# A change to a kernel

A Trainium2 kernel in Tile. Each change is traced through the code before it is run; then its result is given, and at the end why.

## The inputs

From the reference program:

~~~python
kernel_name = 'mk_perceiver_d2_seqx_r4_c8f04e'
~~~

The reference program's inputs, by name, type and shape:

~~~text
x: float32 [2, 256, 256]
ctx_1024: float32 [2, 4096, 256]
mask_1x1xSxS2_ik0: int32 [1, 1, 256, 4096]
L0_attn_W_DQ: float32 [256, 32]
L0_attn_b_DQ: float32 [32]
L0_attn_W_UQ: float32 [32, 1024]
L0_attn_b_UQ: float32 [1024]
L0_attn_W_DKV: float32 [256, 32]
L0_attn_b_DKV: float32 [32]
L0_attn_W_UK: float32 [32, 1024]
L0_attn_b_UK: float32 [1024]
L0_attn_W_UV: float32 [32, 1024]
L0_attn_b_UV: float32 [1024]
L0_attn_W_QR: float32 [32, 256]
L0_attn_b_QR: float32 [256]
L0_attn_W_KR: float32 [256, 32]
L0_attn_b_KR: float32 [32]
L0_attn_W_O: float32 [1024, 256]
L0_attn_b_O: float32 [256]
L0_ffn_gate_w: float32 [8, 256]
L0_ffn_we_gate: float32 [8, 256, 688]
L0_ffn_we_up: float32 [8, 256, 688]
L0_ffn_we_down: float32 [8, 688, 256]
L0_ffn_sw_gate: float32 [256, 688]
L0_ffn_sw_up: float32 [256, 688]
L0_ffn_sw_down: float32 [688, 256]
L1_xattn_w_out: float32 [256, 256]
L1_xattn_b_out: float32 [256]
L1_attn_Wq: float32 [256, 256]
L1_attn_bq: float32 [256]
L1_attn_Wk: float32 [256, 256]
L1_attn_bk: float32 [256]
L1_attn_Wv: float32 [256, 256]
L1_attn_bv: float32 [256]
L1_ffn_sim_matrix: float32 [256, 16]
L1_ffn_gates: float32 [16]
L1_ffn_q_proj: float32 [16, 256, 64]
L1_ffn_k_proj: float32 [16, 256, 64]
L1_ffn_v_proj: float32 [16, 256, 64]
L1_ffn_o_proj: float32 [16, 64, 256]
~~~

## The kernel

This version passes the check below. Parts that the changes do not touch are left out, as marked.

~~~python
import math
from contextlib import ExitStack
import concourse.bass as bass
import concourse.tile as tile
from concourse import mybir
from concourse.masks import make_identity
from concourse._compat import with_exitstack
F32 = mybir.dt.float32
BF16 = mybir.dt.bfloat16
I32 = mybir.dt.int32
AF = mybir.ActivationFunctionType
ALU = mybir.AluOpType
AX = mybir.AxisListType
PSUM = bass.MemoryType.PSUM
P = 128
B, S, D = 2, 256, 256
NT = 4
S2 = 4096
NKC = S2 // P
NEG = -1e20
@with_exitstack
def tile_perceiver(ctx: ExitStack, tc: tile.TileContext, t):
    nc = tc.nc
    def pool(es, name, bufs, space=None):
        kw = {} if space is None else {"space": space}
        return es.enter_context(tc.tile_pool(name=name, bufs=bufs, **kw))
# ... lines 27 to 30 left out
    def evac(out, in_):
        turn[0] ^= 1
        if turn[0]:
            nc.vector.tensor_copy(out, in_)
        else:
            nc.scalar.copy(out, in_)
    def bcast(ap, n):
        return ap.unsqueeze(len(ap.shape)).to_broadcast(list(ap.shape) + [n])
    x = cst.tile([P, NT, D], F32, name="x")
    xn = cst.tile([P, NT, D], F32, name="xn")
    xnT = cst.tile([P, 2, NT * P], F32, name="xnT")
    nc.sync.dma_start(x, t["x"].rearrange("b (q p) d -> p (b q) d", p=P))
    V = big.tile([P, B * NKC, 16 * 17 + 16], F32, name="V")
# ... lines 44 to 47 left out
    ident = cst.tile([P, P], F32, name="ident")
    make_identity(nc, ident)
    identb = cst.tile([P, P], BF16, name="identb")
    nc.vector.tensor_copy(identb, ident)
    eps = cst.tile([P, 1], F32, name="eps")
    nc.gpsimd.memset(eps, 1e-5)
    ones = cst.tile([P, P], F32, name="ones")
    nc.gpsimd.memset(ones, 1.0)
    upper = cst.tile([P, P], F32, name="upper")
# ... lines 57 to 60 left out
    falling = cst.tile([P, 16], F32, name="falling")
    nc.gpsimd.iota(falling, pattern=[[-1, 16]], base=16, channel_multiplier=0, allow_small_or_imprecise_dtypes=True)
    stack = cst.tile([P, 32], F32, name="stack")
    for g in range(4):
        nc.gpsimd.tensor_copy(stack[32 * g : 32 * g + 32, :], ident[32 * g : 32 * g + 32, 32 * g : 32 * g + 32])
    mvc = cst.tile([P, NT, 2], F32, name="mvc")
    mvd = cst.tile([P, NT, 2], F32, name="mvd")
    gw = cst.tile([P, 2, 8], F32, name="gw")
    ready = cst.tile([P, 1], F32, name="ready")
    def get_ready(func):
        tc.keep_in_program_order(nc.scalar.activation(ready, eps, func))
    def layernorm_stats(mv, sm, tt):
        st = sm.tile([P, 6], F32, name="st", bufs=2)
        nc.vector.bn_stats(st, x[:, tt, :])
        nc.vector.bn_aggr(mv[:, tt, :], st)
    def layernorm_T(es, tag, scale_rows=None, mv=None, then=None, between=None, turn=None):
        sm = pool(es, f"ln_{tag}", 1)
        pt, name = turn or (pool(es, f"lnp_{tag}", 2, PSUM), "ps_t")
        if mv is None:
            mv = sm.tile([P, NT, 2], F32, name="mv")
            for tt in range(NT):
                layernorm_stats(mv, sm, tt)
        rstd = sm.tile([P, NT], F32, name="rstd")
        rooted = nc.scalar.activation(rstd, mv[:, :, 1], AF.Sqrt, bias=eps)
        if then is not None:
            get_ready(then)
        nc.vector.reciprocal(rstd, rstd)
        if scale_rows is not None:
            nc.vector.tensor_mul(
                rstd.rearrange("p (b q) -> p b q", q=2), rstd.rearrange("p (b q) -> p b q", q=2),
                scale_rows.unsqueeze(1).to_broadcast([P, 2, 2]),
            )
        for tt in range(NT):
            nc.vector.tensor_scalar(
                xn[:, tt, :], x[:, tt, :], mv[:, tt, 0:1], rstd[:, tt : tt + 1],
                op0=ALU.subtract, op1=ALU.mult,
            )
        if between is not None:
            between()
        transpose_tokens(pt, xnT, xn, name)
        return rooted
    def transpose_tokens(pt, dst, src, name="ps_t"):
        for k in range(2):
            ps = pt.tile([P, NT * P], F32, name=name)
            for tt in range(NT):
                nc.tensor.transpose(
                    ps[:, tt * P : (tt + 1) * P], src[:, tt, k * P : (k + 1) * P], ident
                )
            evac(dst[:, k, :], ps)
    def chosen_two(sm, vals, n, tag, far):
        rank = falling[:, 0:n].unsqueeze(1).to_broadcast([P, NT, n])
        top = sm.tile([P, NT], F32, name=f"top{tag}")
        both = sm.tile([P, 2, NT, n], F32, name=f"sel{tag}")
        sel = [both[:, i] for i in range(2)]
        rest = sm.tile([P, NT, n], F32, name=f"rest{tag}")
        for i, v in enumerate((vals, rest)):
            s = sel[i]
            nc.vector.reduce_max(top, v, axis=AX.X)
            nc.vector.tensor_tensor(s, v, bcast(top, n), ALU.is_equal)
            nc.vector.tensor_tensor(s, s, rank, ALU.mult)
            nc.vector.reduce_max(top, s, axis=AX.X)
            nc.vector.tensor_tensor(s, s, bcast(top, n), ALU.is_equal)
            if i == 0:
                nc.vector.scalar_tensor_tensor(rest, s, -far, vals, op0=ALU.mult, op1=ALU.add)
        return both
    maskN = big.tile([P, 2, S2], BF16, name="maskN")
    maskA = big.tile([P, 8, S], BF16, name="maskA")
    maskM = big.tile([P, 24, S], I32, name="maskM")
    anyq = big.tile([P, 2], F32, name="anyq")
    anyb = big.tile([P, S], BF16, name="anyb")
    def step_tiles(s):
        return (2 - 2 * (s % 2), 3 - 2 * (s % 2)), s // 2
    added_tiles = sorted(step_tiles(s)[0][0] * 8 + 2 * step_tiles(s)[1] for s in (1, 3, 5, 7))
    by_vector = [step_tiles(6)[0][0] * 8 + 2 * step_tiles(6)[1]]
    ADDED = {kt: 2 * n for n, kt in enumerate(added_tiles)}
    KEPT = {kt: 2 * n for n, kt in enumerate(k for k in range(0, NKC, 2) if k not in ADDED)}
    TILES, ALWAYS = 15, 9
    dr = pool(ctx, "dram", 1, bass.MemoryType.DRAM)
    xnd = dr.tile([NT * P, D], F32, name="xnd")
    eod = dr.tile([TILES * P, D], F32, name="eod")
    onesd = dr.tile([8, P], F32, name="onesd")
    zerosd = dr.tile([4, 64], F32, name="zerosd")
    maxd = dr.tile([32, S], F32, name="maxd")
    nc.scalar.dma_start(onesd, ones[0:8, :])
    pad = cst.tile([P, 2, 32], F32, name="pad")
# ... lines 146 to 149 left out
    with ExitStack() as es:
# ... lines 151 to 153 left out
        FB = 1024
        def load_ctx(e, fb):
            ct = ctp.tile([P, 2, FB], F32, name="ct")
            nc.sync.dma_start(
                ct, t["ctxT"][e].rearrange("(k p) f -> p k f", p=P)[:, :, fb * FB : (fb + 1) * FB]
            )
            n0 = e * NKC + fb * (FB // P)
            cn = ctp.tile([P, FB // P, D], F32, name="cn")
            nc.sync.dma_start(
                cn,
                t["ctx"][e, fb * FB : (fb + 1) * FB, :].rearrange("(n p) d -> p n d", p=P),
# ... lines 165 to 172 left out
        pp = pool(es, "ph", 3, PSUM)
        pa = pool(es, "pacc", 2, PSUM)
        w1 = wm.tile([P, 2, 2, 97], F32, name="w1")
        nc.vector.memset(w1, 0.0)
        b1 = wm.tile([97, 2], F32, name="b1")
        nc.vector.memset(b1, 0.0)
        for j, at, n in ((0, 0, "DQ"), (0, 64, "DQ"), (1, 0, "DKV"), (1, 64, "KR")):
# ... lines 180 to 186 left out
        wO = wt.tile([P, 8, D], F32, name="wO")
        nc.gpsimd.dma_start(wO, t["L0_attn_W_O"].rearrange("(h p) c -> p h c", p=P))
        wup = wt.tile([33, 3, 1024], F32, name="wup")
        for j, n in enumerate(("UQ", "UK", "UV")):
            nc.gpsimd.dma_start(wup[0:32, j, :], t[f"L0_attn_W_{n}"])
            nc.gpsimd.dma_start(wup[32:33, j, :], t[f"L0_attn_b_{n}"].unsqueeze(0))
        wqr = wt.tile([33, 256], F32, name="wqr")
        nc.gpsimd.dma_start(wqr[0:32, :], t["L0_attn_W_QR"])
        nc.gpsimd.dma_start(wqr[32:33, :], t["L0_attn_b_QR"].unsqueeze(0))
        up = wt.tile([P, 3, 8, 64], F32, name="up")
# ... lines 197 to 201 left out
        M = wm.tile([96, 8, 64], F32, name="M")
        nc.vector.memset(M, 0.0)
        N4 = wm.tile([P, 2, D], F32, name="N4")
        bO = wm.tile([P, D], F32, name="bO")
        nc.gpsimd.dma_start(bO, t["L0_attn_b_O"].partition_broadcast(P))
        with nc.allow_non_contiguous_dma(reason="small"):
            nc.gpsimd.dma_start(gw, t["gate_wT"].rearrange("(k p) e -> p k e", p=P))
        def factor(j):
            pv = pp.tile([P, 2, D], F32, name="ph").rearrange("p a b -> p (a b)").rearrange("p (h c) -> p h c", c=64)
            for h in range(8):
                nc.tensor.transpose(pv[:, h, 0:33], wup[:, j, h * P : (h + 1) * P], ident[0:33, 0:33])
            nc.scalar.copy(up[:, j, :, 0:33], pv[:, :, 0:33])
        def mla_weights():
            for j in range(1, 3):
                factor(j)
            pm = pp.tile([P, 2, D], F32, name="ph")
# ... lines 218 to 229 left out
            pn = pp.tile([P, 2, D], F32, name="ph")
# ... lines 231 to 237 left out
        def mla_bias():
            pb = pp.tile([P, 2, D], F32, name="ph")
# ... lines 240 to 245 left out
            rows = ctp.tile([P, 2, FB], F32, name="ct")[:, 0, 0:D]
            nc.scalar.copy(rows, pb[:, 0, :])
            pb = pp.tile([P, 2, D], F32, name="ph")
            nc.tensor.matmul(pb[:, 0, :], lhsT=ones, rhs=rows, start=True, stop=True)
            nc.vector.tensor_add(bO, pb[:, 0, :], bO)
        anyp = mp.tile([P, 2, 8], F32, name="anyp")
        def mask_part(i, pp):
            if i < 16:
                qb, c = i // 8, i % 8
                mi = mp.tile([P, 512], I32, name="mi", bufs=2)
                nc.scalar.dma_start(mi, t["mask"][0, 0, qb * P : (qb + 1) * P, c * 512 : (c + 1) * 512])
                dst = maskN[:, qb, c * 512 : (c + 1) * 512]
                nc.vector.tensor_scalar(dst, mi, 0.0, NEG, op0=ALU.is_equal, op1=ALU.mult)
                nc.vector.reduce_max(anyp[:, qb, c : c + 1], dst, axis=AX.X)
            elif i == 16:
                nc.vector.reduce_max(anyq, anyp, axis=AX.X)
                nc.vector.tensor_scalar(anyq, anyq, NEG / 2, None, op0=ALU.is_gt)
                rows = mp.tile([P, 2, P], F32, name="anyrows")
                nc.vector.tensor_copy(rows, bcast(anyq, P))
                pq = pp.tile([P, 2, D], F32, name="ph")
# ... lines 266 to 271 left out
            else:
                kt = 2 * (i - 17)
                mi = mp.tile([P, 512], I32, name="mi", bufs=2)
                v = mi.rearrange("p (n q) -> p n q", q=S)
                nc.scalar.dma_start(v, t["maskT"][kt * P : (kt + 2) * P, :].rearrange("(n p) q -> p n q", p=P))
                rows = anyb.unsqueeze(1).to_broadcast([P, 2, S])
                if kt in ADDED:
                    dst = maskA[:, ADDED[kt] : ADDED[kt] + 2, :]
                    nc.vector.scalar_tensor_tensor(dst, v, 0.0, rows, op0=ALU.is_equal, op1=ALU.mult)
                    nc.vector.tensor_scalar(dst, dst, NEG, None, op0=ALU.mult)
                else:
                    dst = maskM[:, KEPT[kt] : KEPT[kt] + 2, :]
                    nc.vector.scalar_tensor_tensor(dst, v, 0.0, rows, op0=ALU.is_equal, op1=ALU.mult)
                    nc.vector.tensor_scalar(dst, dst, -1.0, 1.0, op0=ALU.mult, op1=ALU.add)
        def columns(s):
            return 17 + min(16, max(0, (3 * (s - 20) + 1) // 2))
        pairs = [(e, fc) for e in range(B) for fc in range(0, NKC, 2)]
        acc = {}
        def second(e, fc, g, cn):
            for j in range(2):
                for qb in range(2):
                    nc.tensor.matmul(
# ... lines 294 to 296 left out
                        start=(fc + j == 0),
                        stop=(fc + j == NKC - 1),
                    )
            if fc + 2 == NKC:
                for qb in range(2):
                    xs = x[:, e * 2 + qb, :]
                    nc.vector.tensor_add(xs, acc[e][qb], xs)
        waiting = None
        for e, fc in pairs:
            fb = fc // 8
            if fc % 8 == 0:
                nxt = (e, fb + 1) if fb + 1 < 4 else (e + 1, 0)
                if nxt[0] < B:
                    cts[nxt] = load_ctx(*nxt)
            if fc == 0:
                acc[e] = [pa.tile([P, D], F32, name=f"acc{qb}") for qb in range(2)]
            ct, cn = cts[(e, fb)]
            ph = pp.tile([P, 2, D], F32, name="ph")
# ... lines 315 to 321 left out
            g = gp.tile([P, 2, D], F32, name="g")
# ... lines 323 to 326 left out
            s = e * 16 + fc // 2
            with tc.issue_after(gelu.ins):
                for i in (s,) if s < 16 else (16,) if s == 19 else range(columns(s), columns(s + 1)):
                    mask_part(i, pp)
        second(*waiting)
        get_ready(AF.Sqrt)
        factor(0)
        layernorm_T(es, "b", then=AF.Exp, between=mla_weights, turn=(pp, "ph"))
        mla_bias()
    with ExitStack() as es:
# ... lines 337 to 342 left out
        scale = 1.0 / math.sqrt(128 + 32)
        cq = wk.tile([P, NT * P], F32, name="cq")
        ck_ = wk.tile([P, NT * P], F32, name="ck_")
        nc.gpsimd.memset(cq[96:128, :], 0.0)
        for j, (dst, m) in enumerate(((ck_, 96), (cq, 97))):
            jj = 1 - j
            pc = p_sc.tile([P, 512], F32, name="sc")
# ... lines 350 to 354 left out
        ckv = wk.tile([P, NT, 32], F32, name="ckv")
        G = wk.tile([P, 4, NT * P], F32, name="G")
        def keys_of(p):
            pg = p_sc.tile([P, 512], F32, name="sc")
            for j in range(2):
                nc.tensor.matmul(
                    pg[64 * j : 64 * j + 64, :], lhsT=M[:, 2 * p + j, :], rhs=ck_[0:96, :], start=True, stop=True
                )
            nc.vector.tensor_scalar_mul(G[:, p, :], pg, scale)
        def tokens_of_latents():
            pk = p_j.tile([P, D], F32, name="pj")[:, 0:P].rearrange("p (n c) -> p n c", c=32)
            for tt in range(NT):
                nc.tensor.transpose(pk[:, tt, :], ck_[0:32, tt * P : (tt + 1) * P], ident[0:32, 0:32])
            nc.vector.tensor_copy(ckv, pk)
        def scores(b, p):
            scs = [p_sc.tile([P, 2, S], F32, name="sc") for _ in range(2)]
# ... lines 371 to 378 left out
            for j in range(2):
                sc = scs[j]
                mx = wk2.tile([P, 2], F32, name="mx", bufs=4)
                nc.vector.tensor_reduce(mx, sc, axis=AX.X, op=ALU.max, negate=True)
                pr = wk2.tile([P, 2, S], F32, name="pr", bufs=6)
                den = wk2.tile([P, 2], F32, name="den", bufs=4)
# ... lines 385 to 393 left out
        uT = wk.tile([P, B, 2, S], F32, name="uT")
        def turned_probs(prs):
            prTs = []
            for j in range(2):
                pT = p_t.tile([P, 2, S], F32, name="pT")
# ... lines 399 to 403 left out
                prT = wk2.tile([P, 2, S], F32, name="prT", bufs=8)
# ... lines 405 to 407 left out
        def values(b, grp, prTs):
            pu = p_u.tile([P, S], F32, name="pu")
            for kb in range(2):
                for j in (3, 0, 1, 2):
                    nc.tensor.matmul(
                        pu[32 * j : 32 * j + 32, :], lhsT=ckv[:, 2 * b + kb, :], rhs=prTs[j][:, kb, :],
                        start=(kb == 0), stop=(kb == 1),
                    )
            nc.vector.tensor_copy(uT[:, b, grp, :], pu)
        def project_out(b):
            for qb in range(2):
                tt = b * 2 + qb
                px = p_j.tile([P, D], F32, name="pj")
                for grp in range(2):
                    nc.tensor.matmul(
                        px, lhsT=uT[:, b, grp, qb * P : (qb + 1) * P], rhs=N4[:, grp, :],
                        start=(grp == 0), stop=(grp == 1),
                    )
                nc.vector.tensor_add(x[:, tt, :], px, x[:, tt, :])
                layernorm_stats(mvc, wk, tt)
# ... lines 428 to 432 left out
        def finish_pair(b, p, prs):
            prTs, turned = turned_probs(prs)
            four.extend(prTs)
            if p % 2:
                with tc.issue_after(turned.ins):
                    values(b, p // 2, four)
                four.clear()
                if p == 3:
                    project_out(b)
# ... lines 442 to 454 left out
    with ExitStack() as es:
        wp = pool(es, "moe_w", 2)
        DF = 688
        NC6 = 6
        size = [P] * 5 + [DF - 5 * P]
        def load_expert(e, into=None):
# ... lines 461 to 466 left out
            wg, wu, wd = into or (
                wp.tile([P, 2, DF], F32, name="wg"), wp.tile([P, 2, DF], F32, name="wu"),
                wp.tile([P, NC6, D], F32, name="wd"),
# ... lines 470 to 479 left out
        sm = pool(es, "moe_s", 1)
# ... lines 481 to 483 left out
        steps = sm.tile([P, 4], F32, name="steps")
        nc.gpsimd.iota(steps, pattern=[[P, 4]], base=0, channel_multiplier=0, allow_small_or_imprecise_dtypes=True)
        place = sm.tile([P, P], F32, name="place")
        nc.gpsimd.iota(place, pattern=[[1, P]], base=1, channel_multiplier=0, allow_small_or_imprecise_dtypes=True)
        tiles = sm.tile([P, TILES], F32, name="tiles")
        nc.gpsimd.iota(tiles, pattern=[[1, TILES]], base=0, channel_multiplier=0, allow_small_or_imprecise_dtypes=True)
        token = sm.tile([P, NT], F32, name="token")
        nc.gpsimd.iota(token, pattern=[[P, NT]], base=0, channel_multiplier=1, allow_small_or_imprecise_dtypes=True)
        upto = sm.tile([P, 8, 8], F32, name="upto")
# ... lines 493 to 496 left out
        def token_tile(tt):
            return [xnT[:, k, tt * P : (tt + 1) * P] for k in range(2)]
        def up(xT, w):
            wg, wu, _ = w
            ga = ps.tile([P, 512], F32, name="ga")
            gb = ps.tile([P, 512], F32, name="gb")
            ua = ps.tile([P, 512], F32, name="ua")
# ... lines 504 to 506 left out
            h = hp.tile([P, DF], F32, name="h")
# ... lines 508 to 513 left out
        def turned(h):
            pT = ps.tile([P, 8, P], F32, name="pT")
            for c in range(NC6):
                m = size[c]
                nc.tensor.transpose(pT[0:m, c, :], h[:, c * P : c * P + m], ident)
            hT = hp.tile([P, NC6, P], F32, name="hT")
            nc.scalar.copy(hT[:, 0:4, :], pT[:, 0:4, :])
            nc.vector.tensor_copy(hT[:, 4, :], pT[:, 4, :])
            turned_last[0] = nc.vector.tensor_copy(hT[0 : size[5], 5, :], pT[0 : size[5], 5, :])
            return hT
        def down(hT, w):
            py = ps.tile([P, D], F32, name="py")
            for c in range(NC6):
                m = size[c]
                nc.tensor.matmul(py, lhsT=hT[0:m, c, :], rhs=w[2][0:m, c, :], start=(c == 0), stop=(c == NC6 - 1))
            return py
        def gathered(j, xg=None):
            xg = hp.tile([P, D], F32, name="xg") if xg is None else xg
            nc.gpsimd.indirect_dma_start(
                out=xg, out_offset=None, in_=xnd,
                in_offset=bass.IndirectOffsetOnAxis(ap=slot_token[:, j : j + 1], axis=0),
            )
            return xg
        def slot_tile(xg):
            px = ps2.tile([P, D], F32, name="px")
            for k in range(2):
                nc.tensor.transpose(px[:, k * P : (k + 1) * P], xg[:, k * P : (k + 1) * P], ident)
            xT = hp.tile([P, 2, P], F32, name="xT")
            nc.vector.tensor_copy(xT, px.rearrange("p (k q) -> p k q", k=2))
            return [xT[:, k, :] for k in range(2)]
        def keep(j, py):
            eo = hp.tile([P, D], F32, name="eo")
            nc.scalar.copy(eo, py)
            nc.scalar.dma_start(eod[j * P : (j + 1) * P, :], eo)
        def add_shared(tt, py):
            nc.vector.tensor_add(x[:, tt, :], py, x[:, tt, :])
        pl = ps2.tile([P, D], F32, name="px")[:, 0 : NT * 8].rearrange("p (n e) -> p n e", e=8)
# ... lines 551 to 556 left out
        prob = sm.tile([P, NT, 8], F32, name="prob")
        red = sm.tile([P, NT], F32, name="red")
# ... lines 559 to 564 left out
        two = chosen_two(sm, prob, 8, "moe", 4.0)
        chosen = sm.tile([P, NT, 8], F32, name="chosen")
# ... lines 567 to 569 left out
        pc = ps2.tile([P, D], F32, name="px")[:, 0:64].rearrange("p (a n e) -> p a n e", a=2, e=8)
# ... lines 571 to 573 left out
        before = sm.tile([P, NT + 1, 8], F32, name="before")
# ... lines 575 to 577 left out
        more = sm.tile([P, 8, 4], F32, name="more")
# ... lines 579 to 581 left out
        count = sm.tile([P, 8], F32, name="count")
        nc.vector.reduce_sum(count, more, axis=AX.X)
        sums = sm.tile([P, 8, 8], F32, name="sums")
        nc.vector.tensor_tensor(sums, upto, count.unsqueeze(1).to_broadcast([P, 8, 8]), ALU.mult)
        end = sm.tile([P, 8], F32, name="end")
        nc.vector.reduce_sum(end, sums, axis=AX.X)
        past = sm.tile([1, TILES, 8], F32, name="past")
# ... lines 589 to 591 left out
        which = sm.tile([1, TILES + 1], F32, name="which")
# ... lines 593 to 595 left out
        whichi = sm.tile([1, TILES + 1], I32, name="whichi")
        nc.vector.tensor_copy(whichi, which)
        rank = sm.tile([P, NT, 8], F32, name="rank")
        nc.vector.tensor_add(rank, pc[:, 1], before[:, 0:NT, :])
        part = sm.tile([P, 2, NT, 8], F32, name="part")
        nc.vector.tensor_tensor(part, two, rank.unsqueeze(1).to_broadcast([P, 2, NT, 8]), ALU.mult)
        rk = sm.tile([P, 2, NT], F32, name="rk")
# ... lines 603 to 607 left out
        tl = sm.tile([P, 2, NT], F32, name="tl")
        nc.vector.reduce_sum(tl, part, axis=AX.X)
        over = sm.tile([P, 2, NT, 3], F32, name="over")
# ... lines 611 to 613 left out
        dv = sm.tile([P, 2, NT], F32, name="dv")
# ... lines 615 to 617 left out
        inplace = sm.tile([P, 2, NT, P], F32, name="inplace")
        intile = sm.tile([P, 2, NT, TILES], F32, name="intile")
# ... lines 620 to 628 left out
        pt = ps2.tile([P, D], F32, name="px")[:, 0:TILES]
# ... lines 630 to 635 left out
        slot_token = sm.tile([P, TILES], I32, name="slot_token")
        nc.vector.tensor_copy(slot_token, pt)
        nc.vector.scalar_tensor_tensor(tl, tl, float(P), rk, op0=ALU.mult, op1=ALU.add)
        slot = sm.tile([P, 2, NT], I32, name="slot")
        nc.vector.tensor_scalar_add(slot, tl, -1.0)
        def expert_of(j):
            return nc.values_load(
                whichi[0:1, j : j + 1], engines=[mybir.EngineType.SP], min_val=0, max_val=7,
                skip_runtime_bounds_check_because="a sum of eight comparisons, at most seven by the minimum",
            )
# ... lines 646 to 656 left out
        def rest(j):
            with tc.If(n_tiles > j):
                load_expert(expert_of(j), shared)
                xg = hp.tile([P, D], F32, name="xgr", bufs=1)
                xT = slot_tile(gathered(j, xg))
                keep(j, down(turned(up(xT, shared)), shared))
                if j + 1 < TILES:
                    rest(j + 1)
# ... lines 665 to 671 left out
        G = {}
        for n, u in enumerate(work):
# ... lines 674 to 702 left out
            if u == ("e", 3):
                nc.vector.tensor_tensor(part, two, prob.unsqueeze(1).to_broadcast([P, 2, NT, 8]), ALU.mult)
                cw = sm.tile([P, 2, NT], F32, name="cw")
# ... lines 706 to 710 left out
            if u == ("e", ALWAYS - 1):
                for tt in range(NT):
                    for i in range(2):
                        G[tt, i] = hp.tile([P, D], F32, name="G", bufs=8)
# ... lines 715 to 719 left out
    wh = last.enter_context(tc.tile_pool(name="ha_w", bufs=1, side="right"))
    wq = wh.tile([P, 3, 2, D], F32, name="wq")
    bq = wh.tile([P, 3, 2], F32, name="bq")
    dft = wh.tile([P, 2, D], F32, name="dft")
    gates = wh.tile([P, 16], F32, name="gates")
    sig = wh.tile([P, 16], F32, name="sig")
    with ExitStack() as es:
        kp = pool(es, "xk", 1)
        sm = pool(es, "xa", 2)
        wk = pool(es, "xa1", 1)
        UNITS = [(b, h) for b in range(B) for h in range(16)]
        KEYS = 5
        kbuf = []
        for i in range(KEYS):
            kbuf.append(kp.tile([P, 1024], F32, name=f"keys{i}"))
        def load_keys(u):
            if u >= len(UNITS):
                return
            b, h = UNITS[u]
            for g in range(4):
                nc.sync.dma_start(
                    kbuf[u % KEYS][32 * g : 32 * g + 16, :],
                    t["ctxT"][b, 16 * h : 16 * h + 16, g * 1024 : (g + 1) * 1024],
                )
        def set_ones(i, queues):
            for g in range(4):
                queues[g % len(queues)].dma_start(
                    kbuf[i][32 * g + 16 : 32 * g + 32, :],
                    onesd.rearrange("a b -> (a b)").unsqueeze(0).to_broadcast([16, 1024]),
                )
# ... lines 750 to 752 left out
        wo = wk.tile([P, 2, D], F32, name="wo")
        nc.sync.dma_start(wo, t["w_outT"].rearrange("(k p) c -> p k c", p=P))
        bo = wk.tile([P, D], F32, name="bo")
        nc.gpsimd.dma_start(bo, t["L1_xattn_b_out"].partition_broadcast(P))
        QN = 5
        q0 = wk.tile([P, QN, S], F32, name="q0")
# ... lines 759 to 785 left out
        p_e = pool(es, "xa_e", 3, PSUM)
        p_a = pool(es, "xa_a", 1, PSUM)
        pa = p_a.tile([P, S], F32, name="pav")
        ao = xn
        LEAD = 12
        mxs = {}
        nc.vector.tensor_copy(pad[:, :, 0:16], xn[:, 0:2, 0:16])
        pt = p_e.tile([P, 512], F32, name="pe")[:, 0:S]
# ... lines 794 to 800 left out
        def max_mms(i):
            u, s = divmod(i, 8)
            b, h = UNITS[u]
            qb, c, gp = s // 4, (s // 2) % 2, s % 2
            if s == 3:
                load_keys(u + 2)
                load_queries(u + 2, (nc.sync,))
            if s == 0:
                mxs[u] = sm.tile([P, 2, 4], F32, name="mx", bufs=3)
            pm = p_s.tile([P, 2, 512], F32, name="pm")
            for j in range(2):
                g = 2 * gp + j
                nc.tensor.matmul(
                    pm[:, j, :], lhsT=q0[32 * g : 32 * g + 32, u % QN, qb * P : (qb + 1) * P],
                    rhs=kbuf[u % KEYS][32 * g : 32 * g + 32, c * 512 : (c + 1) * 512], start=True, stop=True,
                )
            junk = sm.tile([P, 2, 512], F32, name="junk", bufs=1)
            view = maskN[:, qb, :].rearrange("p (g c k) -> p g c k", g=4, c=2)[:, 2 * gp : 2 * gp + 2, c, :]
            nc.vector.tensor_tensor_reduce(
                out=junk, in0=pm, in1=view, scale=1.0, scalar=-3.0e38, op0=ALU.add, op1=ALU.max,
                accum_out=mxs[u][:, qb, s % 4 : s % 4 + 1],
            )
        def reduce_max_of(u):
            last_max = nc.vector.tensor_reduce(mneg[:, :, 0], mxs.pop(u), axis=AX.X, op=ALU.max, negate=True)
            rows = sm.tile([P, 2, 32], F32, name="mrows")
            nc.vector.transpose(rows.rearrange("p t i -> p (t i)"), mneg.rearrange("p t i -> p (t i)"))
            nc.sync.dma_start(maxd[u].rearrange("(t n i) -> n t i", t=2, n=4), rows[0:P:32])
            nc.sync.dma_start(q0[16:P:32, u % QN, :], maxd[u].unsqueeze(0).to_broadcast([4, S]))
            return last_max
        mneg = wk.tile([P, 2, 32], F32, name="mneg")
        nc.vector.memset(mneg, 0.0)
        av4 = wk.tile([P, 4, S], F32, name="av4")
        def finish(u):
            nc.scalar.copy(av4[:, u % 4, :], pa)
        def combine_four(u):
            pt = p_e.tile([P, 512], F32, name="pe")[:, 0:S]
            for n in range(4):
                nc.tensor.matmul(pt[32 * n : 32 * n + 32, :], lhsT=stack, rhs=av4[:, n, :], start=True, stop=True)
            avs = sm.tile([P, S], F32, name="avs")
            nc.scalar.copy(avs, pt)
            return avs
        def divide_four(u, avs):
            b, h = UNITS[u - 3]
            pt = p_e.tile([P, 512], F32, name="pe")[:, 0:S]
            for qb in range(2):
                nc.tensor.transpose(pt[:, qb * P : (qb + 1) * P], avs[:, qb * P : (qb + 1) * P], ident)
            ptv = pt.rearrange("p (t n w) -> p t n w", t=2, n=4)
            den = sm.tile([P, 2, 4], F32, name="den4")
            nc.vector.reciprocal(den, ptv[:, :, :, 16])
            return nc.vector.tensor_tensor(
                ao[:, 2 * b : 2 * b + 2, 16 * h : 16 * h + 64].rearrange("p t (n w) -> p t n w", w=16),
                ptv[:, :, :, 0:16], bcast(den, 16), ALU.mult,
            )
        def combine(u):
            b, h = UNITS[u]
            av = av4[:, u % 4, :]
            pt = p_e.tile([P, 512], F32, name="pe")
# ... lines 858 to 862 left out
            den = sm.tile([P, 2], F32, name="den")
            nc.vector.reciprocal(den, ptv[:, :, 16:17].rearrange("p t w -> p (t w)"))
            return nc.vector.tensor_tensor(
                ao[:, 2 * b : 2 * b + 2, 16 * h : 16 * h + 16], ptv[:, :, 0:16], bcast(den, 16), ALU.mult
            )
        held = []
        later = []
        done = summed = divided = None
        n_steps = 8 * len(UNITS)
        for T in range(-LEAD, n_steps + 4):
            i = T + LEAD
            tiles = []
            if 0 <= T < n_steps:
                u, s = divmod(T, 8)
                b, h = UNITS[u]
                gs, tp = step_tiles(s)
                for g in gs:
                    pe = p_e.tile([P, 512], F32, name="pe")
                    kt = g * 8 + 2 * tp
                    added = kt in ADDED
                    if added:
                        nc.tensor.matmul(
                            pe, lhsT=identb, rhs=maskA[:, ADDED[kt] : ADDED[kt] + 2, :].rearrange("p j q -> p (j q)"),
                            start=True, stop=False,
                        )
                    tiles.append((g, kt, pe, added))
            if i < n_steps:
                max_mms(i)
            for kt, e in later:
                mul = nc.vector.scalar_tensor_tensor(
                    e, e, 3.0e38, maskM[:, KEPT[kt] : KEPT[kt] + 2, :], op0=ALU.min, op1=ALU.mult
                )
                if divided is not None:
                    tc.add_manual_dep(
                        mul.ins, divided.ins.name,
                        mybir.DependencyInfo(mybir.DependencyClass.NoSync, mybir.DependencyReason.DATA),
                        reason="order",
                    )
            later = []
            if tiles:
                for j in range(2):
                    for g, kt, pe, added in tiles:
                        k0 = (2 * tp + j) * P
                        nc.tensor.matmul(
                            pe[:, j * S : (j + 1) * S], lhsT=kbuf[u % KEYS][32 * g : 32 * g + 32, k0 : k0 + P],
                            rhs=q0[32 * g : 32 * g + 32, u % QN, :], start=not added, stop=(j == 1 or not added),
                        )
                now = []
                for g, kt, pe, added in tiles:
                    e = sm.tile([P, 2, S], F32, name="e", bufs=10)
                    nc.scalar.activation(e.rearrange("p j q -> p (j q)"), pe, AF.Exp, scale=1.0 / 16.0)
                    if not added:
                        if kt in by_vector or (i >= n_steps and g == gs[0]):
                            later.append((kt, e))
                        else:
                            ei = e.bitcast(I32)
                            nc.gpsimd.tensor_tensor(ei, ei, maskM[:, KEPT[kt] : KEPT[kt] + 2, :], ALU.mult)
                    now.append((kt, e))
                if T == n_steps - 1:
                    tc.keep_in_program_order(nc.scalar.activation(sig, gates, AF.Exp, scale=-1.0))
                    nc.vector.tensor_scalar_add(sig, sig, 1.0)
                    nc.vector.reciprocal(sig, sig)
                    get_ready(AF.Sqrt)
            if summed is not None:
                divided = divide_four(*summed)
                summed = None
            if done is not None and done >= len(UNITS) - 4:
                divided = combine(done)
            elif done is not None and done % 4 == 3:
                summed = (done, combine_four(done))
            done = None
            if len(held) == 3 or (held and not tiles):
                hu, hs, ht = held.pop(0)
                hb, hh = UNITS[hu]
                for j in range(2):
                    for m, (kt, e) in enumerate(ht):
                        n = 2 * j + m
                        nc.tensor.matmul(
                            pa[32 * n : 32 * n + 32, :], lhsT=V[:, hb * NKC + kt + j, 17 * hh : 17 * hh + 32],
# ... lines 942 to 946 left out
            if tiles:
                held.append((u, s, now))
            if i % 8 == 7 and i < n_steps:
                last_max = reduce_max_of(i // 8)
                if i == 7:
                    with tc.issue_after(last_max.ins):
                        for tt in range(NT):
                            nc.vector.tensor_add(x[:, tt, :], x[:, tt, :], bo)
        wqe = wh.tile([P, 3, 2, D], F32, name="wqe")
        wqf = wqe.rearrange("p j m d -> p (j m d)")
        for n0 in (0, 8):
            pm = p_s.tile([P, 2, 512], F32, name="pm")
# ... lines 959 to 965 left out
            nc.vector.tensor_copy(wqf[:, n0 * P : n1 * P], pmf[:, 0 : (n1 - n0) * P])
        if done is not None:
            combine(done)
        transpose_tokens(p_s, xnT, ao, "pm")
        for tt in range(NT):
            po = p_e.tile([P, D], F32, name="pe")
# ... lines 972 to 978 left out
    mvf = wl.tile([P, NT, 2], F32, name="mvf")
    WD = wl.tile([P, 3, 2, D], F32, name="WD")
    bD = wl.tile([P, 3, D], F32, name="bD")
    nc.gpsimd.memset(bD, 0.0)
    with ExitStack() as es:
        p_w = pool(es, "ha_w", 3, PSUM)
        for j in (1, 2, 0):
            pw = p_w.tile([P, 512], F32, name="pw")
# ... lines 987 to 993 left out
        for j in (1, 2, 0):
            pw = p_w.tile([P, 512], F32, name="pw")
# ... lines 996 to 1000 left out
    with ExitStack() as es:
        wk = pool(es, "ha", 1)
        wk2 = pool(es, "ha2", 2)
        idft = wk.tile([P, 2, D], F32, name="idft")
        nc.sync.dma_start(idft, t["idft"].rearrange("(k p) e -> p k e", p=P))
        sim = wl.tile([P, 2, 16], F32, name="sim")
        with nc.allow_non_contiguous_dma(reason="small"):
            nc.sync.dma_start(sim, t["L1_ffn_sim_matrix"].rearrange("(k p) e -> p k e", p=P))
        proj = wl.tile([P, 3, 2, 1024], F32, name="proj")
# ... lines 1010 to 1015 left out
        oproj = wl.tile([P, 8, D], F32, name="oproj")
# ... lines 1017 to 1021 left out
        NR = D // 2 + 1
        def spectrum(j, b):
            pf = ps.tile([P, 2, D], F32, name="pf")
            for tb in range(2):
                tt = 2 * b + tb
                for k in range(2):
                    nc.tensor.matmul(
                        pf[:, tb, :], lhsT=xnT[:, k, tt * P : (tt + 1) * P], rhs=WD[:, j, k, :],
                        start=(k == 0), stop=False,
                    )
                nc.tensor.matmul(pf[:, tb, :], lhsT=ones, rhs=bD[:, j, :], start=False, stop=True)
            return pf
        def magnitudes(eng, sq, tag):
            n = sq.shape[1]
            eng.tensor_tensor(sq[:, :, 1 : NR - 1], sq[:, :, 1 : NR - 1], sq[:, :, NR:D], ALU.add)
            mag = wk2.tile([P, n, NR], F32, name=f"mag{tag}")
            nc.scalar.activation(mag, sq[:, :, 0:NR], AF.Sqrt)
            return mag
        def product_real(out, tmp, a, b_, conj):
            nc.vector.tensor_mul(out[:, :, 0:NR], a[:, :, 0:NR], b_[:, :, 0:NR])
            nc.vector.tensor_mul(tmp, a[:, :, NR:D], b_[:, :, NR:D])
            orr = out[:, :, 1 : NR - 1]
            nc.vector.tensor_tensor(orr, orr, tmp, ALU.add if conj else ALU.subtract)
        def product_imag(out, tmp, a, b_, conj):
            oi = out[:, :, NR:D]
            nc.vector.tensor_mul(oi, a[:, :, NR:D], b_[:, :, 1 : NR - 1])
            nc.vector.tensor_mul(tmp, a[:, :, 1 : NR - 1], b_[:, :, NR:D])
            nc.vector.tensor_tensor(oi, oi, tmp, ALU.subtract if conj else ALU.add)
        xks = {}
        def keys_values(b, fk, fv):
            eng = nc.gpsimd if b else nc.vector
            ks = wk2.tile([P, 2, D], F32, name="ks")
            nc.scalar.copy(ks, fk)
            sq = wk2.tile([P, 4, D], F32, name="sqkv")
            nc.scalar.activation(sq[:, 0:2, :], fk, AF.Square)
            nc.scalar.activation(sq[:, 2:4, :], fv, AF.Square)
            xk = wk2.tile([P, 2, D], F32, name="xk")
            tmp = wk2.tile([P, 2, NR - 2], F32, name="tmp")
            product_real(xk, tmp, fv, ks, False)
            mag = magnitudes(eng, sq, "kv")
            tmp = wk2.tile([P, 2, NR - 2], F32, name="tmp")
# ... lines 1063 to 1070 left out
        def query_magnitudes(fq):
            sq = wk2.tile([P, 2, D], F32, name="sqq")
            nc.scalar.activation(sq, fq, AF.Square)
            mag = magnitudes(nc.gpsimd, sq, "q")
            nc.gpsimd.tensor_scalar_add(mag, mag, 1e-8)
            return mag
        def query_units(fq, mag):
            qn = wk2.tile([P, 2, D], F32, name="qn")
            nc.vector.reciprocal(mag, mag)
            nc.vector.tensor_mul(qn[:, :, 0:NR], fq[:, :, 0:NR], mag)
            nc.vector.tensor_mul(qn[:, :, NR:D], fq[:, :, NR:D], mag[:, :, 1 : NR - 1])
            return qn
        def running_sum(b):
            pc = ps2.tile([P, 2, D], F32, name="pc")
            nc.tensor.matmul(pc[:, 0, :], lhsT=upper, rhs=xks[b][:, 0, :], start=True, stop=True)
            nc.tensor.matmul(pc[:, 1, :], lhsT=ones, rhs=xks[b][:, 0, :], start=True, stop=False)
            nc.tensor.matmul(pc[:, 1, :], lhsT=upper, rhs=xks[b][:, 1, :], start=False, stop=True)
            return pc
        def back(b, pc, qn):
            z = wk2.tile([P, 2, D], F32, name="z")
            tmp = wk2.tile([P, 2, NR - 2], F32, name="tmp")
            product_real(z, tmp, pc, qn, True)
            tmp = wk2.tile([P, 2, NR - 2], F32, name="tmp")
            product_imag(z, tmp, pc, qn, True)
            pt = ps.tile([P, 2, S], F32, name="pf")
# ... lines 1096 to 1098 left out
            zT = wk2.tile([P, 2, S], F32, name="zT")
            nc.scalar.copy(zT, pt)
            po = ps.tile([P, 2, D], F32, name="pf")
# ... lines 1102 to 1121 left out
        sims = wl.tile([P, 2, 16], F32, name="sims")
# ... lines 1123 to 1126 left out
        pg = ps.tile([P, 2, D], F32, name="pf")
        for k in range(2):
            nc.tensor.matmul(pg[:, 0, 0:16], lhsT=ones, rhs=sims[:, k, :], start=(k == 0), stop=(k == 1))
        rs = wl.tile([P, 16], F32, name="rs")
# ... lines 1131 to 1135 left out
    with ExitStack() as es:
# ... lines 1137 to 1141 left out
        pa = pool(es, "me_a", 4, PSUM)
        E = 16
        sq = wk2.tile([P, D], F32, name="sq2")
        rn = wk.tile([P, NT], F32, name="rn")
# ... lines 1146 to 1148 left out
        early = wk.tile([P, 1], F32, name="early")
# ... lines 1150 to 1152 left out
        select = wk.tile([E, E, 64], F32, name="select")
        nc.gpsimd.tensor_copy(select, bcast(ident[0:E, 0:E], 64))
        selectf = select.rearrange("e f d -> e (f d)")
        causal = wk.tile([P, 2, S], F32, name="causal")
# ... lines 1157 to 1161 left out
        pg = pa.tile([P, 2, S], F32, name="pa")
# ... lines 1163 to 1168 left out
        lg = wk.tile([P, NT, E], F32, name="lg")
# ... lines 1170 to 1173 left out
        rw = wk.tile([P, NT, E], F32, name="rw")
        nc.vector.tensor_scalar_max(rw, lg, 0.0)
        red = wk.tile([P, NT], F32, name="red2")
# ... lines 1177 to 1179 left out
        two = chosen_two(wk, lg, E, "me", 1e4)
        sel = two[:, 0]
        nc.vector.tensor_add(sel, two[:, 0], two[:, 1])
        mask = wk.tile([P, NT, E], F32, name="mask")
        nc.vector.tensor_scalar(mask, lg, 0.0, None, op0=ALU.is_gt)
        none = wk.tile([P, NT], F32, name="none")
# ... lines 1186 to 1193 left out
        qkv = wk.tile([P, NT, 4, 64], F32, name="qkv")
        def project(tt, j):
            pp = pb.tile([P, 1024], F32, name="pp")
# ... lines 1197 to 1202 left out
            pw = wk2.tile([P, 1024], F32, name="pw", bufs=3)
# ... lines 1204 to 1215 left out
        def attention(b):
            tts = (2 * b, 2 * b + 1)
            pt = pa.tile([P, 2, S], F32, name="pa")
# ... lines 1219 to 1221 left out
            qkT = wk2.tile([64, 2, S], F32, name="qkT")
            nc.scalar.copy(qkT, pt[0:64])
            yield
            psc = pa.tile([P, 2, S], F32, name="pa")
# ... lines 1226 to 1229 left out
            sc = wk2.tile([P, 2, S], F32, name="sc2")
            mx = wk2.tile([P, 2], F32, name="mx2")
# ... lines 1232 to 1237 left out
            pr = wk2.tile([P, 2, S], F32, name="pr2")
            den = wk2.tile([P, 2], F32, name="den2")
# ... lines 1240 to 1246 left out
            pt = pa.tile([P, 2, S], F32, name="pa")
            for n, tt in enumerate(tts):
                nc.tensor.transpose(pt[0:E, 0, n * P : (n + 1) * P], rw[:, tt, :], ident)
            rwT = wk2.tile([E, S], F32, name="rwT")
            nc.scalar.copy(rwT, pt[0:E, 0, :])
            R = wk2.tile([P, 8, S], F32, name="R")
            for h in range(2):
                pR = pb.tile([P, 1024], F32, name="pp")
# ... lines 1255 to 1262 left out
            pt = pa.tile([P, 2, S], F32, name="pa")
# ... lines 1264 to 1266 left out
            prT = wk2.tile([P, 3 * P], F32, name="prT2")
            nc.scalar.copy(prT, pt.rearrange("p a b -> p (a b)")[:, 0 : 3 * P])
            yield
            pv = pa.tile([P, 2, S], F32, name="pa")
# ... lines 1271 to 1274 left out
            at = wk2.tile([P, S], F32, name="at")
# ... lines 1276 to 1281 left out
            po = pa.tile([P, 2, D], F32, name="pa")
# ... lines 1283 to 1303 left out
_AS_THEY_COME = [
# ... lines 1305 to 1311 left out
def _spectra():
    import numpy as np
    k, n = np.arange(D // 2 + 1), np.arange(D)
    angle = 2.0 * np.pi * np.outer(n, k) / D
    twice = np.where((k == 0) | (k == D // 2), 1.0, 2.0)
    dft = np.concatenate([np.cos(angle), -np.sin(angle[:, 1:-1])], axis=1)
    idft = np.concatenate([np.cos(angle) * twice, -2.0 * np.sin(angle[:, 1:-1])], axis=1).T / D
    return np.ascontiguousarray(dft.astype(np.float32)), np.ascontiguousarray(idft.astype(np.float32))
def kernel(**inputs):
# ... lines 1321 to 1335 left out
    for n, a in laid.items():
        a = np.ascontiguousarray(a)
        arrays[f"in_{n}"] = a
        t[n] = nc.dram_tensor(f"in_{n}", a.shape, mybir.dt.from_np(a.dtype), kind="ExternalInput").ap()
    t["out"] = nc.dram_tensor("out_0", (B, S, D), F32, kind="ExternalOutput").ap()
# ... lines 1341 to 1345 left out
~~~

## The check

Each version is built for the chip and then run in the instruction-level simulator with its race detector on. The run must end, and the outputs must be finite and agree with the reference within bounds. A version can fail by a data race, a semaphore race, a deadlock, NaN or inf, wrong values, a read of memory that it has not written, or a refusal by the build. The simulator fills memory that was never written with NaN and refuses most reads of bytes that still belong to an earlier tile. Tile gives a tile its slot at its first write; tiles of one tag take their slots in the order in which the code first writes them, while other ready work may be reordered; a deadlock over slots is found when the kernel is built.

## Change 1, to the kernel above

~~~diff
--- before.py
+++ after.py
@@ -128,12 +128,14 @@
     maskM = big.tile([P, 24, S], I32, name="maskM")
     anyq = big.tile([P, 2], F32, name="anyq")
     anyb = big.tile([P, S], BF16, name="anyb")
-    def step_tiles(s):
-        return (2 - 2 * (s % 2), 3 - 2 * (s % 2)), s // 2
-    added_tiles = sorted(step_tiles(s)[0][0] * 8 + 2 * step_tiles(s)[1] for s in (1, 3, 5, 7))
-    by_vector = [step_tiles(6)[0][0] * 8 + 2 * step_tiles(6)[1]]
-    ADDED = {kt: 2 * n for n, kt in enumerate(added_tiles)}
-    KEPT = {kt: 2 * n for n, kt in enumerate(k for k in range(0, NKC, 2) if k not in ADDED)}
+    def first_bank(s):
+        return 16 * (1 - s % 2) + 2 * (s // 2), 16 * (1 - s % 2) + 2 * (s // 2) + 1
+    def second_bank(s):
+        return 8 + s, 24 + s
+    BANKS = [first_bank(s) for s in range(8)] + [second_bank(s) for s in range(8)]
+    by_vector = [first_bank(s)[0] for s in (2, 6)]
+    ADDED = {first_bank(s)[0]: 2 * n for n, s in enumerate((1, 3, 5, 7))}
+    KEPT = {kt: 2 * n for n, kt in enumerate(b[0] for b in BANKS if b[0] not in ADDED)}
     TILES, ALWAYS = 15, 9
     dr = pool(ctx, "dram", 1, bass.MemoryType.DRAM)
     xnd = dr.tile([NT * P, D], F32, name="xnd")
@@ -270,10 +272,10 @@
                     nc.vector.tensor_scalar_mul(maskN[:, qb, :], maskN[:, qb, :], anyq[:, qb : qb + 1])
                 nc.vector.tensor_copy(anyb, pq[:, 0, :])
             else:
-                kt = 2 * (i - 17)
+                kt, k1 = BANKS[i - 17]
                 mi = mp.tile([P, 512], I32, name="mi", bufs=2)
                 v = mi.rearrange("p (n q) -> p n q", q=S)
-                nc.scalar.dma_start(v, t["maskT"][kt * P : (kt + 2) * P, :].rearrange("(n p) q -> p n q", p=P))
+                nc.scalar.dma_start(v, t["maskT"].rearrange("(n p) q -> p n q", p=P)[:, kt : k1 + 1 : k1 - kt, :])
                 rows = anyb.unsqueeze(1).to_broadcast([P, 2, S])
                 if kt in ADDED:
                     dst = maskA[:, ADDED[kt] : ADDED[kt] + 2, :]
@@ -867,25 +869,42 @@
             )
         held = []
         later = []
+        EB = 10
         done = summed = divided = None
         n_steps = 8 * len(UNITS)
+        def energies(u, pe, kt, j, added):
+            g, k0 = kt // 8, kt % 8 * P
+            nc.tensor.matmul(
+                pe[:, j * S : (j + 1) * S], lhsT=kbuf[u % KEYS][32 * g : 32 * g + 32, k0 : k0 + P],
+                rhs=q0[32 * g : 32 * g + 32, u % QN, :], start=not added, stop=(j == 1 or not added),
+            )
+        def exponentials(pe, bank, added, on_vector):
+            kt = bank[0]
+            e = sm.tile([P, 2, S], F32, name="e", bufs=EB)
+            nc.scalar.activation(e.rearrange("p j q -> p (j q)"), pe, AF.Exp, scale=1.0 / 16.0)
+            if not added:
+                if on_vector:
+                    later.append((kt, e))
+                else:
+                    ei = e.bitcast(I32)
+                    nc.gpsimd.tensor_tensor(ei, ei, maskM[:, KEPT[kt] : KEPT[kt] + 2, :], ALU.mult)
+            return bank, e
+        open_bank = None
         for T in range(-LEAD, n_steps + 4):
             i = T + LEAD
-            tiles = []
-            if 0 <= T < n_steps:
+            tiles = 0 <= T < n_steps
+            if tiles:
                 u, s = divmod(T, 8)
                 b, h = UNITS[u]
-                gs, tp = step_tiles(s)
-                for g in gs:
-                    pe = p_e.tile([P, 512], F32, name="pe")
-                    kt = g * 8 + 2 * tp
-                    added = kt in ADDED
-                    if added:
-                        nc.tensor.matmul(
-                            pe, lhsT=identb, rhs=maskA[:, ADDED[kt] : ADDED[kt] + 2, :].rearrange("p j q -> p (j q)"),
-                            start=True, stop=False,
-                        )
-                    tiles.append((g, kt, pe, added))
+                bank = first_bank(s)
+                pe = p_e.tile([P, 512], F32, name="pe")
+                added = bank[0] in ADDED
+                if added:
+                    nc.tensor.matmul(
+                        pe, lhsT=identb,
+                        rhs=maskA[:, ADDED[bank[0]] : ADDED[bank[0]] + 2, :].rearrange("p j q -> p (j q)"),
+                        start=True, stop=False,
+                    )
             if i < n_steps:
                 max_mms(i)
             for kt, e in later:
@@ -900,24 +919,20 @@
                     )
             later = []
             if tiles:
-                for j in range(2):
-                    for g, kt, pe, added in tiles:
-                        k0 = (2 * tp + j) * P
-                        nc.tensor.matmul(
-                            pe[:, j * S : (j + 1) * S], lhsT=kbuf[u % KEYS][32 * g : 32 * g + 32, k0 : k0 + P],
-                            rhs=q0[32 * g : 32 * g + 32, u % QN, :], start=not added, stop=(j == 1 or not added),
-                        )
-                now = []
-                for g, kt, pe, added in tiles:
-                    e = sm.tile([P, 2, S], F32, name="e", bufs=10)
-                    nc.scalar.activation(e.rearrange("p j q -> p (j q)"), pe, AF.Exp, scale=1.0 / 16.0)
-                    if not added:
-                        if kt in by_vector or (i >= n_steps and g == gs[0]):
-                            later.append((kt, e))
-                        else:
-                            ei = e.bitcast(I32)
-                            nc.gpsimd.tensor_tensor(ei, ei, maskM[:, KEPT[kt] : KEPT[kt] + 2, :], ALU.mult)
-                    now.append((kt, e))
+                energies(u, pe, bank[0], 0, added)
+            if open_bank is not None:
+                ou, os, ope, onow = open_bank
+                half = os % 2
+                energies(ou, ope, second_bank(os)[half], half, False)
+                onow.append(exponentials(ope, second_bank(os), False, False))
+                open_bank = None
+            if tiles:
+                energies(u, pe, bank[1], 1, added)
+                ope = p_e.tile([P, 512], F32, name="pe")
+                half = 1 - s % 2
+                energies(u, ope, second_bank(s)[half], half, False)
+                now = [exponentials(pe, bank, added, bank[0] in by_vector or i >= n_steps)]
+                open_bank = (u, s, ope, now)
                 if T == n_steps - 1:
                     tc.keep_in_program_order(nc.scalar.activation(sig, gates, AF.Exp, scale=-1.0))
                     nc.vector.tensor_scalar_add(sig, sig, 1.0)
@@ -935,15 +950,17 @@
                 hu, hs, ht = held.pop(0)
                 hb, hh = UNITS[hu]
                 for j in range(2):
-                    for m, (kt, e) in enumerate(ht):
+                    for m, (bank, e) in enumerate(ht):
                         n = 2 * j + m
                         nc.tensor.matmul(
-                            pa[32 * n : 32 * n + 32, :], lhsT=V[:, hb * NKC + kt + j, 17 * hh : 17 * hh + 32],
+                            pa[32 * n : 32 * n + 32, :], lhsT=V[:, hb * NKC + bank[j], 17 * hh : 17 * hh + 32],
                             rhs=e[:, j, :], start=(hs == 0), stop=(hs == 7),
                         )
                 if hs == 7:
                     finish(hu)
                     done = hu
+            elif tiles:
+                nc.tensor.matmul(pa[:, 0:32], lhsT=identb, rhs=identb[:, 0:32], start=True, stop=True)
             if tiles:
                 held.append((u, s, now))
             if i % 8 == 7 and i < n_steps:
~~~

### Trace

1. The hunks, in order.
 - Hunk 1: `step_tiles` is replaced by `first_bank`, `second_bank`, `BANKS`, and new `by_vector`, `ADDED`, `KEPT`. These index maskA (8 rows), maskM (24 rows) and V.
 - Hunk 2: `mask_part` takes `kt, k1 = BANKS[i - 17]` and loads two token tiles with a stepped slice of `maskT`.
 - Hunk 3: adds `EB = 10`, `energies`, `exponentials` and `open_bank`. One `pe` tile is opened per trip before `max_mms`.
 - Hunk 4: the matmul order changes. Each trip makes a first bank and half of a second bank (both tag "pe"), and the second bank is finished in the next trip.
 - Hunk 5: the V index becomes `bank[j]`. A dummy matmul into `pa[:, 0:32]` is added under `elif tiles`.

2. Do the banks cover the 32 token tiles once? `first_bank` gives (16,17), (0,1), (18,19), (2,3), (20,21), (4,5), (22,23), (6,7) for s = 0..7. `second_bank` gives (8,24), (9,25) up to (15,31). That is 0..7, 16..23, 8..15 and 24..31, each once. First elements are unique, so dictionary keys do not clash.

3. Mask rows. `ADDED` is {0:0, 2:2, 4:4, 6:6}, rows 0..7 of maskA's 8. `KEPT` takes the 12 remaining keys in the order 16, 18, 20, 22, 8..15, with values 0..22, and the slice of 15 ends at row 24. maskM has 24 rows. `columns` runs from 17 to 33, so `i - 17` is 0..15 and every entry of BANKS is written once before the attention loop.

4. The stepped load. For (16,17) the slice is `16:18:1`, tiles 16 and 17. For (8,24) it is `8:25:16`, tiles 8 and 24. For (15,31) it is `15:32:16`, inside the 32. Result [P, 2, 256] matches `v`. The partition is dim 0 on the SBUF side and the step sits on the DRAM side, so no SBUF operand gains a partition step. Stepped slices of an access pattern already occur in `rows[0:P:32]`.

5. Operands of `energies`. `g = kt // 8`, `k0 = kt % 8 * P`: for tile 25, g = 3 and k0 = 128. kbuf group g holds keys g*1024 onward, so tile 25 begins at key 3200 = 3*1024+128. lhsT and rhs both start at partition 32g. Output is `pe[:, j*256:(j+1)*256]`, within one 2 KiB bank.

6. Accumulation flags. For added banks the identity matmul has start=True over all 512 columns, then both halves add with start=False; matmuls between them go to other banks. For other banks each half has start=True. The second start clears the written bits of the bank but not the first half's data, and no half accumulates further, so both halves stay valid for `exponentials`.

7. Is `now` complete when used? At trip T, `now` holds the first e, and the same list object sits in `open_bank` and in `held`. At T+1 `onow.append` adds the second. It is popped at T+3 (three held entries). The last step, T = 255, has its second bank closed at T = 256 and is popped at T = 258, inside the range that ends at 259. Each pop then has two entries, and n = 2j+m is 0..3, each written for hs = 0..7 with start at 0 and stop at 7. V index `hb*NKC + bank[j]` pairs with `e[:, j]`. Every token tile contributes once; `stack` sums the four groups.

8. Slots of "e". Before the pop at T, live tiles are two each for T-3, T-2, T-1 and one for T: seven of ten. The tile first written at T reuses the one ten earlier, of step T-5, whose PV matmuls were issued at T-2. No cycle.

9. Slots of "pe" (3). At T the order of first writes is pe(T), ope(T), then any `pt` of `combine_four`, `divide_four` or `combine`. When ope(T) needs a slot, pe(T) and ope(T-1) may hold two, so the third serves it. ope(T) holds one slot into T+1 while pt and pe(T+1) use the others; pt is freed by reads that do not wait on ope(T). pe(T+1) needs one of the two circulating slots, and ope(T) closes after j0 of pe(T+1), leading to no mutual wait.

10. Does the masking reach every kept e? `later` is rebound in the outer function, and `exponentials` reads the current binding through its closure, after `later = []` of that trip. Keys 18 and 22 go there, are multiplied at T+1 and read by PV at T+3. Others use the int32 product on GpSimd, both inputs I32 in SBUF. The second banks never go to `later`, including the last one at T = 256. Names such as `bank`, rebound in the pop loop, are set again before their next use.

11. Two row tiles in one bank: the second bank takes half 0 from g = 1 and half 1 from g = 3. The Trainium skill's PSUM page says different row tiles must not write one bank at the same time and that software must keep them apart; there is no arbitration. Tested at T = 4 (even): `half = 1 - s % 2` = 1, so g = 3. At T = 5, `half = os % 2` = 0, so g = 1. Between them lie the PV matmuls of T = 4 (K = 128, all rows), the identity matmul of the added bank (all rows), max matmuls on g = 2, 3 and j0 on g = 0. At T = 5 the own half is g = 1; at T = 6 the other half is g = 3, and between lie PV (all rows), max matmuls on g = 0, 1 and j0 on g = 2.

12. Ends of that separation. For T = 0, 1, 2 nothing is popped; the `elif tiles` matmul with identb (K = 128, all rows) stands there instead. From T = 3 a pop happens each trip, up to T = 258. After max matmuls stop (i ≥ 256) PV remains, and at T = 255 to 256 PV of T = 255 is between. The TensorE page says MATMULs start and complete in program order, so a full-row matmul must wait for row group 1 or 3 and the later half follows it.

13. Can the scheduler take the open half ahead of the separators? It depends only on kbuf, q0 and its already allocated tile, so it may be ready while PV or j0 waits. Its place in the code is after them, PV inputs were made at least two trips earlier, and the dummy is always ready. The printed lines add no explicit edge, so this stays open as a residual risk.

14. The dummy writes pa with identb [128,128] and [128,32], bf16 into fp32 PSUM, at T = 0..2 only. No read occurs before hs = 0 restarts all four quadrants at T = 3 with start=True. It cannot fall within a group, since held is three long afterwards.

15. Tail and buffers. `get_ready(AF.Sqrt)` at T = 255 now precedes one Exp at T = 256; the table pass loads a set before each activation needing it, so only time is lost. kbuf reuse: keys of u_i+2 overwrite those of u_i-3 at T = 8(u_i-2)+7, while the open half of u_i-3 ended at T = 8(u_i-2). Parts of `mask_part` are left out, but its changed branch is printed.

16. Weighing: indices, masks, slots and accumulation close. The riskiest new access is the second bank's two row groups, closed by the full-row PV or identb matmul between them in queue order. The remaining doubt is reordering, which would give a PSUM bank conflict. The forecast is a pass.

Verdict before the run: it passes the check (chance of passing: 68 in 100).

### Result

The version failed with a data race.

~~~text
PsumBankConflict: PSUM bank conflict (core 0): PE WRITE(pe_2758) and the earlier PE WRITE(pe_2758) both use PSUM bank 5, partitions 0-31, and nothing orders them: the earlier instruction is PE instruction #843 and engine PE is only synchronized with PE instructions through #837. PSUM collision: two Tensor Engine matmuls from different row tiles (stationary operands at SBUF partitions 96 and 32, tiling mode 32x128) write the same PSUM bank quadrant (partitions 0-127 and 0-127) without ordering. The PE array runs different row tiles of one tiling mode concurrently; on trn2 this is NRT error 1004 (PSUM_COLLISION) at 4 or more fp32 columns per matmul and silently wrong sums at 1-2 columns.
Prior Instruction I-2759 :  PE Matmult out=[dt.float32@pe_2758_set+256:[[512, 128], [1, 256]]] in=[dt.float32@q0_2584_set+122880:[[1280, 32], [1, 256]], dt.float32@keys0_2559_set+98304:[[1024, 32], [1, 128]]] start_tensor_calc=True stop_tensor_calc=True tile_size=(32, 128) tile_position=(96, 0) 
Current Instruction I-2772 :  PE Matmult out=[dt.float32@pe_2758_set:[[512, 128], [1, 256]]] in=[dt.float32@q0_2584_set+40960:[[1280, 32], [1, 256]], dt.float32@keys0_2559_set+32768:[[1024, 32], [1, 128]]] start_tensor_calc=True stop_tensor_calc=True tile_size=(32, 128) tile_position=(32, 0)  update:S[PE_49]+=4
~~~

## Trying a fix

The message names two writes of `pe_2758`, in bank 5: PE #843, from partition 96, then one from partition 32, with PE synchronized only through #837. With `keys0`, they are tile 24 at T = 0 and tile 8 at T = 1, the halves of `second_bank(0)`. The line `return 8 + s, 24 + s` always pairs row groups 1 and 3 in one bank. The identb matmuls that step 11 counts as separators write other tiles; the detector accepts no order from them. A repair must draw both halves of a bank from one row group. Changing `second_bank` does so for all eight pairs and keeps the bank open across two trips; masks, keys and V follow `BANKS`.

~~~diff
--- before.py
+++ after.py
@@ -132,5 +132,6 @@
         return 16 * (1 - s % 2) + 2 * (s // 2), 16 * (1 - s % 2) + 2 * (s // 2) + 1
     def second_bank(s):
-        return 8 + s, 24 + s
+        kt = 24 - 16 * (s % 2) + 2 * (s // 2)
+        return kt, kt + 1
     BANKS = [first_bank(s) for s in range(8)] + [second_bank(s) for s in range(8)]
     by_vector = [first_bank(s)[0] for s in (2, 6)]
~~~

Even steps now pair (24,25) to (30,31) and odd steps (8,9) to (14,15), so each second bank has one row group, as each first bank has. All 32 tiles still occur once, `KEPT` still has twelve distinct keys, and the mask slice has step 1. Tile counts and slot order are unchanged. The remaining risk is a fault later in the attention loop that the stop at T = 1 hid; a pass is likely. Chance of passing: 85 in 100.

The patched version passed the check.

The run confirms that one row group per second bank clears the conflict and that nothing behind it fails; the patched version was not run on a chip. It cures the fault and adds no ordering. One row group per bank was not the only possible repair, so "must" was too strict: a semaphore wait of the closing half on the opening one, or a separate bank for each half, would also meet the rule. It gives up the pairing of groups 1 and 3: a middle trip now closes in one of them and opens in the other. The `elif tiles` matmul stays, though no bank needs a separator now.

## Why change 1 failed

The deciding rule is on the PSUM page of the Trainium skill: different row tiles may not write one bank and quadrant at once, and software must synchronize them. Before the change, both halves of a `pe` tile came from the same `g`, since `k0 = (2 * tp + j) * P` moved only within that group's keys.

By that page, colliding row tiles raise error 1004 on trn2 at four or more columns, and these write 256. Whether this spacing would actually overlap on a chip was not run.

The trace in hindsight. Step 11 raised the right hazard, and step 12 closed it wrongly: "a full-row matmul must wait for row group 1 or 3 and the later half follows it". It took start and completion in program order, with a K = 128 matmul between, for synchronization. The PSUM page that step 11 cited asks software for that, and no printed line of `energies` or the loop makes the closing half wait on the first.

Step 13 noted that "The printed lines add no explicit edge" but treated this only as a matter of reordering. For the checker, two row groups of one tiling mode in one bank and quadrant, without a wait or an explicit drain between them, are a fault in code order too. Step 16 then named the right access as riskiest and closed it with the separators.

Step 6 looked only at flags and columns. The halves' disjoint columns do not help, because the rule goes by bank and quadrant.

Step 10 has a harmless slip: once `i >= n_steps`, the kept first banks with keys 16 and 20 go to `later` too, not to GpSimd.

To carry over. When a change makes two matmuls of one tiling mode, with stationary operands in different row groups, write one PSUM bank and quadrant, look for a semaphore wait or an explicit drain before the later one that covers the earlier one, or keep each bank and quadrant to one row group; other matmuls issued in between do not count as a wait for the checker.
